# A change to a kernel

A Trainium2 kernel in raw Bass. Each change is traced through the code before it is run; then its result is given, and at the end why.

## The inputs

From the reference program:

~~~python
kernel_name = 'mk_adaln_ffn_d2_seqx_r4_dd6d52'
~~~

The reference program's inputs, by name, type and shape:

~~~text
x: float32 [128, 64, 1024]
cond_128: float32 [128, 128]
fside_S_0: float32 [64]
L0_cond_W0: float32 [128, 128]
L0_cond_b0: float32 [128]
L0_cond_W1: float32 [128, 128]
L0_cond_b1: float32 [128]
L0_cond_W2: float32 [128, 8]
L0_cond_b2: float32 [8]
L0_cond_weight: float32 [8, 64, 64, 1]
L0_cond_bias_k: float32 [8, 64]
L0_ffn_A: float32 [1024, 128]
L0_ffn_B: float32 [1024, 128]
L0_ffn_bias: float32 [1024]
L1_cond_weight: float32 [64, 16, 9]
L1_cond_c_weight: float32 [64, 128]
L1_ffn_W_up: float32 [1024, 1024]
L1_ffn_gate_w: float32 [4, 1024]
L1_ffn_expert_bias: float32 [4]
L1_ffn_lora_A: float32 [4, 8, 1024]
L1_ffn_lora_B: float32 [4, 1024, 8]
~~~

## The kernel

This version passes the check below. Parts that the changes do not touch are left out, as marked.

~~~python
import concourse.bass as bass
from concourse import mybir
from contextlib import ExitStack
NB = 128
C = 64
L = 1024
RK = 128
E = 4
R = 8
NG = 4
NS = 32
NT = 64
WC = 36 + L
CH = [(0, 292), (548, 512), (292, 256)]
OFF = [36, 0, 0]
SL = [(0, 2), (4, 8), (2, 4)]
XR = 6
YR = 3
def adaln_ffn(nc, xT, xP, mlp, wkx, Bd, Ad, biasP, ccT, fsX, Td, Wd, Ld, ebias, out):
    fp32 = mybir.dt.float32
    f32r = mybir.dt.float32r
    ALU = mybir.AluOpType
    ACT = mybir.ActivationFunctionType
    AX = mybir.AxisListType
    agbD = nc.dram_tensor("agb_scratch", (NB, C), fp32, kind="Internal").ap()
    aggD = nc.dram_tensor("agg_scratch", (NB, C, C), fp32, kind="Internal").ap()
    ctx = ExitStack()
    with ctx:
        place = {"": (nc.sbuf_base + 31) // 32 * 32}
        def sb(name, shape, dt=fp32):
            size = 4
            for n in shape[1:]:
                size *= n
            place[name] = place[""]
            place[""] += (size + 31) // 32 * 32
            assert place[""] <= nc.sbuf_usable_end, (name, place[""], nc.sbuf_usable_end)
            return nc.alloc_sbuf_tensor_at(name, shape, dt, offset=place[name])
        def over(name, base, shape, start=0, dt=fp32):
            return nc.alloc_sbuf_tensor_at(name, shape, dt, offset=place[base] + 4 * start)
# ... lines 40 to 42 left out
        Ah = sb("Ah", [128, 8, 128], f32r)
        Al = sb("Al", [128, 8, 128], f32r)
        Ar = over("Ar", "Al", [128, 8, 128])
        Bh = sb("Bh", [128, 8, RK], f32r)
        Bl = sb("Bl", [128, 8, RK], f32r)
        Br = over("Br", "Bl", [128, 8, RK])
        Th = sb("Th", [128, NG, 3, 128], f32r)
        Tl = sb("Tl", [128, NG, 3, 128], f32r)
        Tr = over("Tr", "Tl", [128, NG, 3, 128])
        Ls = sb("Ls", [99, L], f32r)
# ... lines 53 to 55 left out
        cbn = sb("cbn", [128, NS, 2])
        cb3 = sb("cb3", [128, NT, 3])
        gsB = sb("gsB", [128, 36])
        csB = sb("csB", [128, 1])
        fsB = sb("fsB", [128, 2])
# ... lines 61 to 67 left out
        agb = sb("agb", [128, 256])
# ... lines 69 to 71 left out
        x1 = sb("x1", [128, XR, 8, 129])
# ... lines 73 to 88 left out
        O = [ctx.enter_context(nc.psum_tensor(f"O{i}", [128, 512], fp32)) for i in range(3)]
        F = [ctx.enter_context(nc.psum_tensor(f"F{i}", [128, 512], fp32)) for i in range(5)]
# ... lines 91 to 107 left out
        agbs = small[:, 768:832]
        ats = over("ats", "Xh", [128, 24], 1024)
        atsT = over("atsT", "Xh", [24, 128], 1056, f32r)
        wkr = over("wkr", "yh", [24, C * C + C])
        wks = over("wks", "yh", [24, C * C + C], 0, f32r)
        wkh = over("wkh", "Wh", [24, C * C + C], 4 * WC, f32r)
        stage = over("stage", "x1", [128, C * C], 2 * 8 * 129)
        ccX = over("ccX", "yl", [128, 2, 4, 2, 4, 16], 1088)
        onesr = over("onesr", "yl", [128, 128], 2112, f32r)
        Lr = over("Lr", "Xh", [96, L], 1536)
        Xr2 = over("Xr2", "yl", [128, 8, 129], 2240)
        def sem(name):
            return ctx.enter_context(nc.semaphore(name))
        g_con, g_wk, g_cc = (sem(n) for n in ("g_con", "g_wk", "g_cc"))
        d_mlp, d_wk, d_b, d_a, d_bi, d_cc, d_fs, d_t, d_l, d_eb = (
            sem(n) for n in ("d_mlp", "d_wk", "d_b", "d_a", "d_bi", "d_cc", "d_fs", "d_t", "d_l", "d_eb"))
        d_w = [sem(f"d_w{k}") for k in range(8)]
        d_z, d_abw, d_gw, d_ag, d_gg, d_st = (
            sem(n) for n in ("d_z", "d_abw", "d_gw", "d_ag", "d_gg", "d_st"))
        d_x = [sem(f"d_x{j}") for j in range(XR)]
        d_rx = [sem(f"d_rx{q}") for q in range(2)]
        p_mlp, p_ag, p_agb, p_b, p_cb, p_ws = (sem(n) for n in ("p_mlp", "p_ag", "p_agb", "p_b", "p_cb", "p_ws"))
        p_u, p_tu, p_v, p_o, p_p, p_c, p_cc, p_zt, p_dl = (sem(n) for n in ("p_u", "p_tu", "p_v", "p_o", "p_p", "p_c", "p_cc", "p_zt", "p_dl"))
        a_mlp, a_wk, a_b, a_ag, a_a, a_t, a_l, a_w, a_ws = (sem(n) for n in ("a_mlp", "a_wk", "a_b", "a_ag", "a_a", "a_t", "a_l", "a_w", "a_ws"))
        a_txh, a_u, a_tu, a_vh, a_xs, a_bi, a_pc, a_yh, a_zt = (sem(n) for n in ("a_txh", "a_u", "a_tu", "a_vh", "a_xs", "a_bi", "a_pc", "a_yh", "a_zt"))
        v_mlp, v_wk, v_ag, v_agb, v_b, v_cs, v_a, v_t, v_cb, v_l, v_w, v_ws = (
            sem(n) for n in ("v_mlp", "v_wk", "v_ag", "v_agb", "v_b", "v_cs", "v_a", "v_t", "v_cb", "v_l", "v_w", "v_ws"))
        v_txl, v_v, v_vl, v_x1, v_d, v_xs, v_ty, v_yl, v_z, v_f = (sem(n) for n in ("v_txl", "v_v", "v_vl", "v_x1", "v_d", "v_xs", "v_ty", "v_yl", "v_z", "v_f"))
        AGB = (O[0], O[1], O[2], F[0], F[1], F[2], F[3], O[0])
        def wkc(j):
            return slice(1024 * j, 1024 * j + (1024 if j < 3 else 1088))
        def pbank(s, g):
            return O[1] if s == 0 and g % 2 == 1 else F[4]
        def raw(s, q):
            return Xr2 if s == 0 and q == 1 else Xr
        def x1_half(s, i):
            o = x1[:, (2 * s + i // 2) % XR]
            return o[:, 0:4, 1:129] if i % 2 == 0 else o[:, 4:8, 0:128]
        block = ctx.enter_context(nc.Block())
        @block.sync
        def _(sp):
            def load_xT(s):
                if s >= NS:
                    return
                if s > 0:
                    sp.wait_ge(p_u, s)
                sp.dma_start(xTr[:, :, :], xT[s]).then_inc(d_z, 16)
            def load_x(t):
                if t >= NT:
                    return
                if t >= XR:
                    sp.wait_ge(v_f, 3 * (t - XR) + 3)
                sp.dma_start(x1[:, t % XR], xP[t]).then_inc(d_x[t % XR], 16)
            def load_agb(s):
                if s >= NS:
                    return
                sp.wait_ge(v_v, s)
                src = agbD[4 * s:4 * s + 4, :].rearrange("(a b) o -> a (b o)", a=1).broadcast_to([128, 256])
                sp.dma_start(agb[:, :], src).then_inc(d_ag, 16)
            def load_agg(s):
                if s >= NS:
                    return
                sp.wait_ge(p_v, s)
                if s == 1:
                    for b in range(4):
                        h, t = b % 2, b // 2
                        sp.dma_start(agg[64 * h:64 * h + 64, t, 64 * h:64 * h + 64],
                                     stage[4 + b:5 + b, :].rearrange("p (i o) -> p i o", i=C)).then_inc(d_gg, 16)
                    return
                for h in range(2):
                    src = aggD[4 * s + h:4 * s + 4:2, :, :].rearrange("t i o -> i t o")
                    sp.dma_start(agg[64 * h:64 * h + 64, :, 64 * h:64 * h + 64], src).then_inc(d_gg, 16)
            def rx(s, q):
                if s >= NS:
                    return
                sp.wait_ge(v_x1, 4 * s + 2 * q + 2)
                if s > 0:
                    sp.wait_ge(v_xs, 2 * s + q)
                for g in range(2):
                    for b in range(4):
                        p0 = 64 * g + 16 * b
                        sp.dma_start(raw(s, q)[:, 4 * g + b, :], x1[p0:p0 + 16, (2 * s + q) % XR, :, :]).then_inc(d_rx[q], 16)
            def store(t):
                sp.wait_ge(v_f, 3 * t + 3)
                sp.dma_start(out[t], osb[:, :, :]).then_inc(d_st, 16)
            sp.dma_start(pack, mlp).then_inc(d_mlp, 16)
            sp.dma_start(wkr[:, :], wkx).then_inc(d_wk, 16)
            load_xT(0)
            sp.dma_start(Br[:, :, :], Bd).then_inc(d_b, 16)
            sp.dma_start(ccs, ccT).then_inc(d_cc, 16)
            sp.dma_start(fsB[:, :], fsX).then_inc(d_fs, 16)
            sp.dma_start(ebb[:, :], ebias.rearrange("(a n) -> a n", a=1).broadcast_to([128, E])).then_inc(d_eb, 16)
            sp.dma_start(Ar[:, :, :], Ad).then_inc(d_a, 16)
            sp.dma_start(Tr[:, :, 0:2, :], Td).then_inc(d_t, 16)
            sp.dma_start(biasb[:, :], biasP.rearrange("(o n) -> o n", o=1).broadcast_to([128, L])).then_inc(d_bi, 16)
            load_x(0)
            load_x(1)
            for k in range(8):
                sp.dma_start(Wr[:, k, :], Wd[:, k, :]).then_inc(d_w[k], 16)
            sp.dma_start(Lr[:, :], Ld).then_inc(d_l, 16)
            load_xT(1)
            load_agg(1)
            load_agb(1)
            rx(0, 0)
            sp.wait_ge(d_gw, 16)
            sp.wait_ge(d_gg, 128)
            load_x(2)
            load_x(3)
            load_xT(2)
            load_agg(2)
            load_agb(2)
            load_x(4)
            load_x(5)
            rx(1, 0)
            rx(1, 1)
            for it in range(NS):
                load_xT(it + 3)
                load_agg(it + 3)
                load_agb(it + 3)
                rx(it + 2, 0)
                store(2 * it)
                load_x(2 * it + 6)
                rx(it + 2, 1)
                store(2 * it + 1)
                load_x(2 * it + 7)
            sp.wait_ge(d_st, 16 * NT)
        @block.gpsimd
        def _(pool):
# ... lines 236 to 248 left out
            pool.tensor_copy(wkh[:, wkc(1)], wkr[:, wkc(1)]).then_inc(g_wk, 1)
            pool.memset(onesr[:, :].bitcast(fp32), 1.0).then_inc(g_con, 1)
            for i in range(E):
                pool.memset(wts[:, i:i + 1], float(E - i)).then_inc(g_con, 1)
# ... lines 253 to 258 left out
        def _(act):
            def copy(dst, src):
                return act.activation(dst, src, ACT.Copy)
            def txh(s):
                if s >= NS:
                    return
                act.wait_ge(d_z, 16 * (s + 1))
                copy(xTh[:, :, :], xTr[:, :, :]).then_inc(a_txh, 1)
            def ut(s):
                if s >= NS:
                    return
                act.wait_ge(p_u, s + 1)
                if s > 0:
                    act.wait_ge(v_vl, s)
                copy(u[:, :], F[4][:, 0:256]).then_inc(a_u, 1)
            def tuu(s):
                if s >= NS:
                    return
                act.wait_ge(p_tu, s + 1)
                copy(u[:, :], F[4][:, 0:256]).then_inc(a_tu, 1)
            def vhi(s):
                if s >= NS:
                    return
                act.wait_ge(v_v, s + 1)
                copy(vh[:, :, :, :, :].rearrange("p q g b n -> p b (q g) n"),
                     v[:, :].rearrange("p (b g n) -> p b g n", b=4, g=4)).then_inc(a_vh, 1)
            def bias(s):
                if s >= NS:
                    return
                for i in range(4):
                    if s == 0 and i == 0:
                        act.wait_ge(d_bi, 16)
                    if s == 0:
                        act.wait_ge((v_ag, a_ag)[(3 + i) % 2 == 0], (3 + i) // 2 + 1)
                    if s == 1:
                        act.wait_ge(v_ty, i + 1)
                    if s == 2:
                        act.wait_ge(v_x1, 4 + i + 1)
                    if s > 2:
                        act.wait_ge(v_ty, 4 * (s - 2) + i + 1)
                    copy(F[i][:, :], biasb[:, 512 * (i % 2):512 * (i % 2) + 512]).then_inc(a_bi, 1)
            def xs(s, q):
                if s >= NS:
                    return
                act.wait_ge(v_d, 2 * s + q + 1)
                copy(Xh[:, q, 2], raw(s, q)[:, :, 1:128:2])
                copy(Xh[:, q, 0:2], Xd[:, q, 0:2]).then_inc(a_xs, 1)
            def pc(s, g):
                if s >= NS:
                    return
                act.wait_ge(p_p, 4 * s + g + 1)
                if s == 0:
                    act.wait_ge(v_x1, g + 1)
                elif s + 1 < NS:
                    act.wait_ge(v_x1, 4 * (s + 1) + g + 1)
                else:
                    act.wait_ge(v_ty, 4 * (s - 1) + g + 1)
                copy(F[g][:, :].rearrange("p (b e i) -> p b e i", b=4, e=2),
                     pbank(s, g)[:, 0:256].rearrange("p (b i) -> p b i", b=4).unsqueeze(2).broadcast_to([128, 4, 2, 64])).then_inc(a_pc, 1)
            def ys(s, q):
                if s >= NS:
                    return
                t = 2 * s + q
                act.wait_ge(v_ty, 4 * s + 2 * q + 2)
                copy(yh[:, t % YR], yr[:, t % YR]).then_inc(a_yh, 1)
            def zt(t):
                act.wait_ge(p_zt, t + 1)
                copy(zst[:, :], O[2][0:99, 0:128]).then_inc(a_zt, 1)
            def evac(c):
                act.wait_ge(p_ag, c + 1)
                copy(stage[:, 512 * c:512 * c + 512], AGB[c][:, :]).then_inc(a_ag, 1)
            def w(k):
                act.wait_ge(d_w[k], 16)
                copy(Wh[:, k, :], Wr[:, k, :]).then_inc(a_w, 1)
            act.wait_ge(p_mlp, 1)
            act.activation(h1, F[4][:, 0:128], ACT.Gelu, bias=b0s).then_inc(a_mlp, 1)
            act.wait_ge(p_mlp, 2)
            act.activation(h2, F[4][:, 128:256], ACT.Gelu, bias=b1s).then_inc(a_mlp, 1)
            act.wait_ge(v_mlp, 2)
            act.activation(atn, att, ACT.Exp, bias=nmx, accum_out=ssum).then_inc(a_mlp, 1)
            act.wait_ge(d_wk, 16)
            copy(wkh[:, wkc(2)], wkr[:, wkc(2)]).then_inc(a_wk, 1)
            copy(wkh[:, wkc(3)], wkr[:, wkc(3)]).then_inc(a_wk, 1)
            act.wait_ge(d_b, 16)
            copy(Bh[:, :, :], Br[:, :, :]).then_inc(a_b, 1)
            txh(0)
            evac(0)
            evac(2)
            evac(4)
            evac(6)
            act.wait_ge(v_ag, 4)
            act.wait_ge(a_ag, 4)
            act.wait_ge(g_con, 6)
            for b in range(4):
                h, t = b % 2, b // 2
                act.dma_start(agg[64 * h:64 * h + 64, t, 64 * h:64 * h + 64],
                              stage[b:b + 1, :].rearrange("p (i o) -> p i o", i=C)).then_inc(d_gg, 16)
            act.wait_ge(v_agb, 1)
            act.dma_start(agbD, agbs).then_inc(d_abw, 16)
            act.wait_ge(d_a, 16)
            copy(Ah[:, :, :], Ar[:, :, :]).then_inc(a_a, 1)
            w(0)
            act.wait_ge(d_abw, 16)
            act.dma_start(agb[:, :], agbD[0:4, :].rearrange("(a b) o -> a (b o)", a=1).broadcast_to([128, 256])).then_inc(d_ag, 16)
            act.dma_start(aggD.rearrange("n i o -> n (i o)"), stage[:, :]).then_inc(d_gw, 16)
            act.wait_ge(v_t, 1)
            copy(Th[:, :, :, :], Tr[:, :, :, :]).then_inc(a_t, 1)
            w(1)
            ut(0)
            tuu(0)
            bias(0)
            w(2)
            w(3)
            vhi(0)
            act.wait_ge(v_wk, 4)
            for k in range(4, 8):
                w(k)
            act.wait_ge(p_cb, 2)
            act.wait_ge(d_abw, 16)
            act.wait_ge(v_x1, 4)
            for g in range(2):
                for b in range(4):
                    p0 = 64 * g + 16 * b
                    act.dma_start(raw(0, 1)[:, 4 * g + b, :], x1[p0:p0 + 16, 1, :, :]).then_inc(d_rx[1], 16)
            act.wait_ge(d_l, 16)
            copy(Ls[0:96, :], Lr[:, :]).then_inc(a_l, 1)
            txh(1)
            xs(0, 0)
            act.wait_ge(v_l, 1)
            xs(0, 1)
            for c in range(3):
                act.wait_ge(p_ws, c + 1)
                copy(Ls[96:99, 128 * SL[c][0]:128 * SL[c][1]], O[c][96:99, OFF[c]:CH[c][1]]).then_inc(a_ws, 1)
            ut(1)
            tuu(1)
            vhi(1)
            pc(0, 0)
            pc(0, 1)
            pc(0, 2)
            ys(0, 0)
            pc(0, 3)
            ys(0, 1)
            bias(1)
            txh(2)
            xs(1, 0)
            bias(2)
            for it in range(NS):
                ut(it + 2)
                tuu(it + 2)
                vhi(it + 2)
                xs(it + 1, 1)
                zt(2 * it)
                txh(it + 3)
                pc(it + 1, 0)
                pc(it + 1, 1)
                pc(it + 1, 2)
# ... lines 415 to 418 left out
                zt(2 * it + 1)
                bias(it + 3)
        @block.vector
        def _(dve):
            def txl(s, h):
                if s >= NS:
                    return
                dve.wait_ge(a_txh, s + 1)
                part = slice(4 * h, 4 * h + 4)
                dve.tensor_tensor(xTl[:, part, :], xTr[:, part, :], xTh[:, part, :].bitcast(fp32), ALU.subtract).then_inc(v_txl, 1)
            def vv(s):
                if s >= NS:
                    return
                dve.wait_ge(p_v, s + 1)
                dve.wait_ge(d_ag, 16 * (s + 1))
                if s == 0:
                    dve.wait_ge(v_cs, 1)
                else:
                    dve.wait_ge(v_vl, s)
                dve.scalar_tensor_tensor(out=v[:, :], in0=agb[:, :], scalar=csB[:, 0:1], in1=F[4][:, 0:256],
                                         op0=ALU.mult, op1=ALU.add).then_inc(v_v, 1)
            def vlo(s):
                if s >= NS:
                    return
                dve.wait_ge(a_vh, s + 1)
                dve.tensor_tensor(vl[:, :, :, :, :].rearrange("p q g b n -> p b (q g) n"),
                                  v[:, :].rearrange("p (b g n) -> p b g n", b=4, g=4),
                                  vh[:, :, :, :, :].bitcast(fp32).rearrange("p q g b n -> p b (q g) n"),
                                  ALU.subtract).then_inc(v_vl, 1)
            def addx(s, i):
                if s >= NS:
                    return
                if i % 2 == 0:
                    t = 2 * s + i // 2
                    dve.wait_ge(d_x[t % XR], 16 * (t // XR + 1))
                dve.wait_ge(p_o, 4 * s + i + 1)
                dst = x1_half(s, i)
                dve.tensor_tensor(dst, F[i][:, :].rearrange("p (c a) -> p c a", c=4), dst, ALU.add).then_inc(v_x1, 1)
            def xd(s, q):
                if s >= NS:
                    return
                dve.wait_ge(d_rx[q], 128 * (s + 1))
                if s > 0:
                    dve.wait_ge(p_c, 4 * (s - 1) + 2 * q + 2)
                x_ = raw(s, q)
                dve.tensor_tensor(Xd[:, q, 0], x_[:, :, 0:128:2], x_[:, :, 1:128:2], ALU.subtract)
                dve.tensor_tensor(Xd[:, q, 1], x_[:, :, 2:129:2], x_[:, :, 1:128:2], ALU.subtract).then_inc(v_d, 1)
            def xs(s, q):
                if s >= NS:
                    return
                dve.wait_ge(a_xs, 2 * s + q + 1)
                dve.tensor_tensor(Xl[:, q, 2], raw(s, q)[:, :, 1:128:2], Xh[:, q, 2].bitcast(fp32), ALU.subtract)
                dve.tensor_tensor(Xl[:, q, 0:2], Xd[:, q, 0:2], Xh[:, q, 0:2].bitcast(fp32), ALU.subtract).then_inc(v_xs, 1)
            def ty(s, g):
                if s >= NS:
                    return
                t = 2 * s + g // 2
                if g % 2 == 0 and t >= YR:
                    dve.wait_ge(p_cc, 3 * (t - YR) + 3)
                dve.wait_ge(p_c, 4 * s + g + 1)
                dve.transpose(yr[:, t % YR].rearrange("p (k r) (g b n) -> p g b k r n", r=2, g=2, b=4)[:, g % 2],
                              F[g][:, :].rearrange("p (b i) -> p b i", i=32)).then_inc(v_ty, 1)
            def ys(s, q):
                if s >= NS:
                    return
                t = 2 * s + q
                dve.wait_ge(a_yh, t + 1)
                dve.tensor_tensor(yl[:, t % YR], yr[:, t % YR], yh[:, t % YR].bitcast(fp32), ALU.subtract).then_inc(v_yl, 1)
            def zc(t):
                zz = zs[:, 0:96].rearrange("p (t n) -> p t n", t=3)
                dve.wait_ge(p_cc, 3 * t + 1)
                dve.scalar_tensor_tensor(out=zl[:, :], in0=gsB[:, :], scalar=cbn[:, t // 2, t % 2:t % 2 + 1], in1=O[0][:, 0:36],
                                         op0=ALU.mult, op1=ALU.add).then_inc(v_z, 1)
                if t > 0:
                    dve.wait_ge(p_zt, t)
                dve.tensor_copy(zs[:, 96:99].bitcast(f32r), cb3[:, t, :])
                dve.wait_ge(v_z, 8 * t + 1)
                dve.tensor_tensor(lg[:, :], zl[:, 0:4], ebb[:, :], ALU.add).then_inc(v_z, 1)
                dve.wait_ge(v_z, 8 * t + 2)
                dve.reduce_max(mx[:, :], lg[:, :], AX.X).then_inc(v_z, 1)
# ... lines 499 to 508 left out
                dve.wait_ge(v_z, 8 * t + 6)
                dve.tensor_copy(zz[:, 0::2, :].bitcast(f32r), zm[:, :].unsqueeze(1).broadcast_to([128, 2, 32])).then_inc(v_z, 1)
                dve.wait_ge(v_z, 8 * t + 7)
                dve.tensor_tensor(zz[:, 1, :].bitcast(f32r), zm[:, :], zz[:, 0, :], ALU.subtract).then_inc(v_z, 1)
            def f(t, c):
                lo, hi = SL[c]
                xs_ = x1[:, t % XR, lo:hi, 1:129] if c != 1 else x1[:, t % XR, lo:hi, 0:128]
                if c == 0 and t > 0:
                    dve.wait_ge(d_st, 16 * t)
                dve.wait_ge(p_dl, 3 * t + c + 1)
                dve.tensor_tensor(osb[:, lo:hi, :], O[c][:, OFF[c]:CH[c][1]].rearrange("p (c a) -> p c a", c=hi - lo), xs_,
                                  ALU.add).then_inc(v_f, 1)
            def evac(c):
                dve.wait_ge(p_ag, c + 1)
                dve.tensor_copy(stage[:, 512 * c:512 * c + 512], AGB[c][:, :]).then_inc(v_ag, 1)
            def w(k):
                dve.wait_ge(a_w, k + 1)
                dve.tensor_tensor(Wl[:, k, :], Wr[:, k, :], Wh[:, k, :].bitcast(fp32), ALU.subtract).then_inc(v_w, 1)
            dve.wait_ge(p_mlp, 3)
            dve.tensor_tensor(att, F[4][:, 384:392], b2s, ALU.add).then_inc(v_mlp, 1)
            dve.wait_ge(v_mlp, 1)
            dve.tensor_reduce(nmx, att, AX.X, ALU.max, negate=True).then_inc(v_mlp, 1)
            dve.wait_ge(a_mlp, 3)
            dve.reciprocal(rs, ssum).then_inc(v_mlp, 1)
            dve.wait_ge(v_mlp, 3)
            dve.tensor_scalar(att, atn, rs, None, ALU.mult).then_inc(v_mlp, 1)
            dve.wait_ge(v_mlp, 4)
            dve.tensor_copy(ats[:, 16:24].bitcast(f32r), att).then_inc(v_mlp, 1)
            dve.wait_ge(v_mlp, 5)
            dve.tensor_tensor(ats[:, 8:16].bitcast(f32r), ats[:, 16:24], att, ALU.subtract).then_inc(v_mlp, 1)
            dve.tensor_scalar(ats[:, 0:8].bitcast(f32r), ats[:, 16:24], -1.0, None, ALU.mult).then_inc(v_mlp, 1)
            dve.wait_ge(g_con, 5)
            for j in range(4):
                if j < 2:
                    dve.wait_ge(g_wk, j + 1)
                else:
                    dve.wait_ge(a_wk, j - 1)
                dve.scalar_tensor_tensor(out=wks[:, wkc(j)], in0=wkr[:, wkc(j)], scalar=low[0:24, 0:1], in1=wkh[:, wkc(j)].bitcast(fp32),
                                         op0=ALU.mult, op1=ALU.subtract).then_inc(v_wk, 1)
                if j == 0:
                    dve.wait_ge(p_mlp, 4)
                    dve.tensor_copy(atsT[:, :], O[0][0:24, 0:128]).then_inc(v_mlp, 1)
            evac(1)
            dve.wait_ge(a_b, 1)
            dve.tensor_tensor(Bl[:, :, :], Br[:, :, :], Bh[:, :, :].bitcast(fp32), ALU.subtract).then_inc(v_b, 1)
            evac(3)
            evac(5)
            evac(7)
            dve.wait_ge(p_agb, 1)
            dve.tensor_copy(agbs, F[4][:, 256:320]).then_inc(v_agb, 1)
            txl(0, 0)
            txl(0, 1)
            dve.wait_ge(a_a, 1)
            dve.tensor_tensor(Al[:, :, :], Ar[:, :, :], Ah[:, :, :].bitcast(fp32), ALU.subtract).then_inc(v_a, 1)
            dve.wait_ge(d_t, 16)
            dve.tensor_tensor(Tr[:, :, 2, :], Tr[:, :, 0, :], Tr[:, :, 1, :], ALU.add).then_inc(v_t, 1)
            dve.wait_ge(p_b, 1)
            dve.tensor_copy(csB[:, :], O[2][:, 64:65]).then_inc(v_cs, 1)
            w(0)
            dve.wait_ge(a_t, 1)
            dve.tensor_tensor(Tl[:, :, :, :], Tr[:, :, :, :], Th[:, :, :, :].bitcast(fp32), ALU.subtract).then_inc(v_t, 1)
            w(1)
            dve.wait_ge(d_fs, 16)
            dve.wait_ge(p_cb, 2)
            for q in range(2):
                dve.tensor_scalar(cbn[:, :, q], O[2][:, 32 * q:32 * q + 32], fsB[:, q:q + 1], None, ALU.add).then_inc(v_cb, 1)
            cbf = cbn[:, :, :].rearrange("p s q -> p (s q)")
            dve.wait_ge(v_cb, 2)
            dve.tensor_copy(cb3[:, :, 2].bitcast(f32r), cbf).then_inc(v_cb, 1)
            vv(0)
            w(2)
            vlo(0)
            w(3)
            addx(0, 0)
            addx(0, 1)
            addx(0, 2)
            addx(0, 3)
            for k in range(4, 8):
                w(k)
            dve.wait_ge(a_l, 1)
            dve.tensor_tensor(Ls[64:96, :], Lr[64:96, :], Ls[64:96, :].bitcast(fp32), ALU.subtract).then_inc(v_l, 1)
            xd(0, 0)
            xd(0, 1)
            xs(0, 0)
            xs(0, 1)
            txl(1, 0)
            txl(1, 1)
            dve.wait_ge(v_cb, 3)
            dve.tensor_tensor(cb3[:, :, 1].bitcast(f32r), cb3[:, :, 2], cbf, ALU.subtract).then_inc(v_cb, 1)
            dve.tensor_scalar(cb3[:, :, 0].bitcast(f32r), cb3[:, :, 2], -1.0, None, ALU.mult).then_inc(v_cb, 1)
            dve.wait_ge(a_ws, 1)
            dve.tensor_copy(gsB[:, :], O[0][:, 0:36]).then_inc(v_ws, 1)
            for c in range(3):
                lo, hi = 128 * SL[c][0], 128 * SL[c][1]
                dve.wait_ge(a_ws, c + 1)
                dve.scalar_tensor_tensor(out=Ls[96:99, lo:hi], in0=O[c][96:99, OFF[c]:CH[c][1]], scalar=low[96:99, 1:2],
                                         in1=Ls[96:99, lo:hi].bitcast(fp32), op0=ALU.mult, op1=ALU.subtract).then_inc(v_ws, 1)
            vv(1)
            vlo(1)
            ty(0, 0)
            ty(0, 1)
            ys(0, 0)
            ty(0, 2)
            ty(0, 3)
            ys(0, 1)
            for i in range(4):
                addx(1, i)
            xd(1, 0)
            txl(2, 0)
            txl(2, 1)
            xs(1, 0)
            dve.wait_ge(d_eb, 16)
            dve.wait_ge(v_cb, 5)
            for it in range(NS):
                t = 2 * it
                xd(it + 1, 1)
                zc(t)
                vv(it + 2)
                vlo(it + 2)
                xs(it + 1, 1)
                addx(it + 2, 0)
                addx(it + 2, 1)
                f(t, 0)
                addx(it + 2, 2)
                addx(it + 2, 3)
                f(t, 1)
# ... lines 635 to 643 left out
                zc(t + 1)
                xs(it + 2, 0)
                ys(it + 1, 1)
                f(t + 1, 0)
                f(t + 1, 1)
                f(t + 1, 2)
        @block.tensor
        def _(pe):
            def unit_u(s):
                if s >= NS:
                    return
                pe.wait_ge(v_txl, 2 * s + 2)
                if s == 0:
                    pe.wait_ge(v_b, 1)
                    pe.wait_ge(v_agb, 1)
                else:
                    pe.wait_ge(v_v, s)
                if s > 1:
                    pe.wait_ge(a_pc, 4 * (s - 1))
                for c in range(8):
                    pe.matmul(F[4][:, 0:256], Bh[:, c, :], xTh[:, c, :], start=c == 0, stop=False)
                    pe.matmul(F[4][:, 0:256], Bh[:, c, :], xTl[:, c, :], start=False, stop=False)
                    last = pe.matmul(F[4][:, 0:256], Bl[:, c, :], xTh[:, c, :], start=False, stop=c == 7)
                last.then_inc(p_u, 1)
            def unit_tu(s):
                if s >= NS:
                    return
                pe.wait_ge(a_u, s + 1)
                pe.transpose(F[4][:, 0:128], u[:, 0:128], ident[:, :])
                pe.transpose(F[4][:, 128:256], u[:, 128:256], ident[:, :]).then_inc(p_tu, 1)
            def unit_v(s):
                if s >= NS:
                    return
                pe.wait_ge(a_tu, s + 1)
                pe.wait_ge(d_gg, 32 * s + 64 + 32 * min(s, 1))
                pe.matmul(F[4][:, 0:128], u[:, 0:128], agg[:, 0, :], start=True, stop=True)
                pe.matmul(F[4][:, 128:256], u[:, 128:256], agg[:, 1, :], start=True, stop=True).then_inc(p_v, 1)
            def unit_o(s, i):
                if s >= NS:
                    return
                q, h = i // 2, i % 2
                if i == 0:
                    pe.wait_ge(v_vl, s + 1)
                if s == 0 and i == 0:
                    pe.wait_ge(v_a, 1)
                pe.wait_ge(a_bi, 4 * s + i + 1)
                for n_, (w, m) in enumerate(((vh, Ah), (vh, Al), (vl, Ah))):
                    last = pe.matmul(F[i][:, :], w[:, q].rearrange("p g b n -> p (g b n)"),
                                     m[:, 4 * h:4 * h + 4, :].rearrange("p c a -> p (c a)"), start=False, stop=n_ == 2,
                                     skip_group_check=True)
                last.then_inc(p_o, 1)
            def unit_p(s, g):
                if s >= NS:
                    return
                if g % 2 == 0:
                    pe.wait_ge(v_xs, 2 * s + g // 2 + 1)
                if s == 0 and g == 0:
                    pe.wait_ge(v_t, 2)
                if g == 0:
                    pe.wait_ge(v_v, min(s + 2, NS))
                elif s > 0:
                    pe.wait_ge(a_pc, 4 * s + g)
                elif g > 1:
                    pe.wait_ge(a_pc, g - 1)
                b0 = 4 * (g % 2)
                for n_, (w, m) in enumerate(((Th, Xh), (Tl, Xh), (Th, Xl))):
                    last = pe.matmul(pbank(s, g)[:, 0:256], w[:, g, 2, :], m[:, g // 2, 2, b0:b0 + 4, :].rearrange("p b i -> p (b i)"),
                                     start=n_ == 0, stop=n_ == 2)
                last.then_inc(p_p, 1)
            def unit_c(s, g):
                if s >= NS:
                    return
                pe.wait_ge(a_pc, 4 * s + g + 1)
                b0 = 4 * (g % 2)
                dst = F[g][:, :].rearrange("p (b e i) -> p e b i", b=4, e=2)
                for e in range(2):
                    for n_, (w, m) in enumerate(((Th, Xh), (Tl, Xh), (Th, Xl))):
                        last = pe.matmul(dst[:, e], w[:, g, e, :], m[:, g // 2, e, b0:b0 + 4, :],
                                         start=False, stop=n_ == 2, skip_group_check=True)
                last.then_inc(p_c, 1)
            def step_c(t, c, k):
                c0, w_ = CH[c]
# ... lines 726 to 736 left out
                if k == 7:
                    last.then_inc(p_cc, 1)
            def unit_zt(t):
                pe.wait_ge(v_z, 8 * t + 8)
                if t > 0:
                    pe.wait_ge(v_f, 3 * t)
                else:
                    pe.wait_ge(v_ws, 4)
                pe.transpose(O[2][0:99, 0:128], zs[:, :], ident[:, :]).then_inc(p_zt, 1)
            def unit_dl(t, c):
                if c == 0:
                    pe.wait_ge(a_zt, t + 1)
                if t == 0 and c == 0:
                    pe.wait_ge(v_l, 1)
                    pe.wait_ge(v_ws, 4)
                pe.matmul(O[c][:, OFF[c]:CH[c][1]], zst[:, :], Ls[:, 128 * SL[c][0]:128 * SL[c][1]], start=False, stop=True,
                          skip_group_check=True).then_inc(p_dl, 1)
            def agg_(c):
                pe.wait_ge(v_wk, c // 2 + 1)
                if c == 0:
                    pe.wait_ge(v_mlp, 8)
                if c == 7:
                    pe.wait_ge(a_ag, 1)
                pe.matmul(AGB[c][:, :], atsT[:, :], wks[:, 512 * c:512 * c + 512], start=True, stop=True).then_inc(p_ag, 1)
            def wsum(c):
                c0, w_ = CH[c]
                for k in range(8):
                    if c == 0:
                        pe.wait_ge(v_w, k + 1)
                    pe.matmul(O[c][:, 0:w_], onesr[:, :], Wh[:, k, c0:c0 + w_], start=k == 0, stop=False)
                    last = pe.matmul(O[c][:, 0:w_], onesr[:, :], Wl[:, k, c0:c0 + w_], start=False, stop=k == 7)
                last.then_inc(p_ws, 1)
            pe.wait_ge(d_mlp, 16)
            pe.matmul(F[4][:, 0:128], W0s, condT, start=True, stop=True).then_inc(p_mlp, 1)
            pe.wait_ge(a_mlp, 1)
            pe.matmul(F[4][:, 128:256], W1s, h1, start=True, stop=True).then_inc(p_mlp, 1)
            pe.wait_ge(a_mlp, 2)
            pe.matmul(F[4][:, 384:392], h2, W2s, start=True, stop=True).then_inc(p_mlp, 1)
            pe.wait_ge(g_con, 3)
            pe.wait_ge(v_mlp, 7)
            pe.transpose(O[0][0:24, 0:128], ats[:, :], ident[:, :]).then_inc(p_mlp, 1)
            for c in range(8):
                agg_(c)
            pe.matmul(F[4][:, 256:320], atsT[:, :], wks[:, 4096:4160], start=True, stop=True).then_inc(p_agb, 1)
            pe.wait_ge(a_ag, 2)
            pe.wait_ge(v_b, 1)
            pe.wait_ge(g_con, 7)
            for c in range(8):
                pe.matmul(O[2][:, 64:66], Bh[:, c, :], onesr[:, 0:2], start=c == 0, stop=False)
                last = pe.matmul(O[2][:, 64:66], Bl[:, c, :], onesr[:, 0:2], start=False, stop=c == 7)
            last.then_inc(p_b, 1)
            unit_u(0)
            unit_tu(0)
            pe.wait_ge(g_cc, 5)
            pe.wait_ge(v_cs, 1)
            for q in range(2):
                for b in range(4):
                    last = pe.matmul(O[2][:, 32 * q:32 * q + 32], ccX[:, q, b].rearrange("p g b n -> p (g b n)"),
                                     condT[:, b:128:4], start=b == 0, stop=b == 3)
                last.then_inc(p_cb, 1)
            unit_v(0)
            for i in range(4):
                unit_o(0, i)
            wsum(0)
            wsum(1)
            wsum(2)
            unit_u(1)
            unit_tu(1)
            unit_v(1)
            pe.wait_ge(v_ws, 3)
            unit_p(0, 0)
            unit_p(0, 1)
            unit_c(0, 0)
            unit_p(0, 2)
            unit_c(0, 1)
            unit_p(0, 3)
            unit_c(0, 2)
            unit_c(0, 3)
            for i in range(4):
                unit_o(1, i)
            for it in range(NS):
# ... lines 818 to 840 left out
_INS = ['x', 'cond_128', 'fside_S_0', 'L0_cond_W0', 'L0_cond_b0', 'L0_cond_W1', 'L0_cond_b1', 'L0_cond_W2', 'L0_cond_b2',
# ... lines 842 to 872 left out
def kernel(**inputs):
# ... lines 874 to 879 left out
    for name, a in laid_out(_np, *[_np.asarray(inputs[n]) for n in _INS]).items():
        a = _np.ascontiguousarray(a)
        arrays[f"in_{name}_dram"] = a
        args.append(nc.dram_tensor(f"in_{name}_dram", a.shape, _mybir.dt.from_np(a.dtype), kind="ExternalInput").ap())
    o = nc.dram_tensor("out_0_dram", (NT, 128, 8, 128), _mybir.dt.float32, kind="ExternalOutput").ap()
# ... lines 885 to 890 left out
~~~

## The check

Each version is built for the chip and then run in the instruction-level simulator with its race detector on. The run must end, and the outputs must be finite and agree with the reference within bounds. A version can fail by a data race, a semaphore race, a deadlock, NaN or inf, wrong values, a read of memory that it has not written, or a refusal by the build. The simulator fills memory that was never written with NaN and refuses most reads of bytes that still belong to an earlier tile.

## Change 1, to the kernel above

~~~diff
--- before.py
+++ after.py
@@ -126,7 +126,7 @@
             sem(n) for n in ("d_z", "d_abw", "d_gw", "d_ag", "d_gg", "d_st"))
         d_x = [sem(f"d_x{j}") for j in range(XR)]
         d_rx = [sem(f"d_rx{q}") for q in range(2)]
-        p_mlp, p_ag, p_agb, p_b, p_cb, p_ws = (sem(n) for n in ("p_mlp", "p_ag", "p_agb", "p_b", "p_cb", "p_ws"))
+        p_mlp, p_ag, p_agb, p_cb, p_ws = (sem(n) for n in ("p_mlp", "p_ag", "p_agb", "p_cb", "p_ws"))
         p_u, p_tu, p_v, p_o, p_p, p_c, p_cc, p_zt, p_dl = (sem(n) for n in ("p_u", "p_tu", "p_v", "p_o", "p_p", "p_c", "p_cc", "p_zt", "p_dl"))
         a_mlp, a_wk, a_b, a_ag, a_a, a_t, a_l, a_w, a_ws = (sem(n) for n in ("a_mlp", "a_wk", "a_b", "a_ag", "a_a", "a_t", "a_l", "a_w", "a_ws"))
         a_txh, a_u, a_tu, a_vh, a_xs, a_bi, a_pc, a_yh, a_zt = (sem(n) for n in ("a_txh", "a_u", "a_tu", "a_vh", "a_xs", "a_bi", "a_pc", "a_yh", "a_zt"))
@@ -162,6 +162,8 @@
                 if s >= NS:
                     return
                 sp.wait_ge(v_v, s)
+                if s == 1:
+                    sp.wait_ge(d_abw, 16)
                 src = agbD[4 * s:4 * s + 4, :].rearrange("(a b) o -> a (b o)", a=1).broadcast_to([128, 256])
                 sp.dma_start(agb[:, :], src).then_inc(d_ag, 16)
             def load_agg(s):
@@ -209,11 +211,12 @@
             load_agg(1)
             load_agb(1)
             rx(0, 0)
+            rx(0, 1)
+            load_xT(2)
             sp.wait_ge(d_gw, 16)
             sp.wait_ge(d_gg, 128)
             load_x(2)
             load_x(3)
-            load_xT(2)
             load_agg(2)
             load_agb(2)
             load_x(4)
@@ -289,7 +292,10 @@
                     if s == 0 and i == 0:
                         act.wait_ge(d_bi, 16)
                     if s == 0:
-                        act.wait_ge((v_ag, a_ag)[(3 + i) % 2 == 0], (3 + i) // 2 + 1)
+                        if i == 0:
+                            act.wait_ge(v_ag, 2)
+                        else:
+                            act.wait_ge(a_ag, i + 2)
                     if s == 1:
                         act.wait_ge(v_ty, i + 1)
                     if s == 2:
@@ -342,64 +348,56 @@
             act.wait_ge(d_b, 16)
             copy(Bh[:, :, :], Br[:, :, :]).then_inc(a_b, 1)
             txh(0)
-            evac(0)
-            evac(2)
-            evac(4)
-            evac(6)
-            act.wait_ge(v_ag, 4)
-            act.wait_ge(a_ag, 4)
+            for c in (0, 2, 4, 5, 6, 7):
+                evac(c)
+            act.wait_ge(v_ag, 2)
+            act.wait_ge(a_ag, 6)
             act.wait_ge(g_con, 6)
             for b in range(4):
                 h, t = b % 2, b // 2
                 act.dma_start(agg[64 * h:64 * h + 64, t, 64 * h:64 * h + 64],
                               stage[b:b + 1, :].rearrange("p (i o) -> p i o", i=C)).then_inc(d_gg, 16)
+            act.wait_ge(d_a, 16)
+            copy(Ah[:, :, :], Ar[:, :, :]).then_inc(a_a, 1)
+            bias(0)
+            ut(0)
             act.wait_ge(v_agb, 1)
             act.dma_start(agbD, agbs).then_inc(d_abw, 16)
-            act.wait_ge(d_a, 16)
-            copy(Ah[:, :, :], Ar[:, :, :]).then_inc(a_a, 1)
+            tuu(0)
             w(0)
-            act.wait_ge(d_abw, 16)
-            act.dma_start(agb[:, :], agbD[0:4, :].rearrange("(a b) o -> a (b o)", a=1).broadcast_to([128, 256])).then_inc(d_ag, 16)
+            vhi(0)
             act.dma_start(aggD.rearrange("n i o -> n (i o)"), stage[:, :]).then_inc(d_gw, 16)
             act.wait_ge(v_t, 1)
             copy(Th[:, :, :, :], Tr[:, :, :, :]).then_inc(a_t, 1)
-            w(1)
-            ut(0)
-            tuu(0)
-            bias(0)
-            w(2)
-            w(3)
-            vhi(0)
+            for k in range(1, 4):
+                w(k)
             act.wait_ge(v_wk, 4)
-            for k in range(4, 8):
-                w(k)
+            w(4)
+            w(5)
+            txh(1)
+            w(6)
+            w(7)
+            act.wait_ge(d_l, 16)
+            copy(Ls[0:96, :], Lr[:, :]).then_inc(a_l, 1)
             act.wait_ge(p_cb, 2)
             act.wait_ge(d_abw, 16)
-            act.wait_ge(v_x1, 4)
-            for g in range(2):
-                for b in range(4):
-                    p0 = 64 * g + 16 * b
-                    act.dma_start(raw(0, 1)[:, 4 * g + b, :], x1[p0:p0 + 16, 1, :, :]).then_inc(d_rx[1], 16)
-            act.wait_ge(d_l, 16)
-            copy(Ls[0:96, :], Lr[:, :]).then_inc(a_l, 1)
-            txh(1)
             xs(0, 0)
+            ut(1)
+            tuu(1)
+            vhi(1)
             act.wait_ge(v_l, 1)
             xs(0, 1)
             for c in range(3):
                 act.wait_ge(p_ws, c + 1)
                 copy(Ls[96:99, 128 * SL[c][0]:128 * SL[c][1]], O[c][96:99, OFF[c]:CH[c][1]]).then_inc(a_ws, 1)
-            ut(1)
-            tuu(1)
-            vhi(1)
             pc(0, 0)
             pc(0, 1)
             pc(0, 2)
             ys(0, 0)
             pc(0, 3)
+            txh(2)
             ys(0, 1)
             bias(1)
-            txh(2)
             xs(1, 0)
             bias(2)
             for it in range(NS):
@@ -430,7 +428,8 @@
                 if s >= NS:
                     return
                 dve.wait_ge(p_v, s + 1)
-                dve.wait_ge(d_ag, 16 * (s + 1))
+                if s > 0:
+                    dve.wait_ge(d_ag, 16 * s)
                 if s == 0:
                     dve.wait_ge(v_cs, 1)
                 else:
@@ -552,50 +551,52 @@
             dve.wait_ge(a_b, 1)
             dve.tensor_tensor(Bl[:, :, :], Br[:, :, :], Bh[:, :, :].bitcast(fp32), ALU.subtract).then_inc(v_b, 1)
             evac(3)
-            evac(5)
-            evac(7)
-            dve.wait_ge(p_agb, 1)
-            dve.tensor_copy(agbs, F[4][:, 256:320]).then_inc(v_agb, 1)
             txl(0, 0)
             txl(0, 1)
+            dve.wait_ge(p_agb, 2)
+            dve.tensor_copy(agbs, O[1][:, 0:64]).then_inc(v_agb, 1)
+            dve.tensor_copy(agb[:, :], F[4][:, 256:512]).then_inc(v_agb, 1)
+            dve.wait_ge(d_t, 16)
+            dve.tensor_tensor(Tr[:, :, 2, :], Tr[:, :, 0, :], Tr[:, :, 1, :], ALU.add).then_inc(v_t, 1)
+            dve.wait_ge(d_fs, 16)
+            dve.wait_ge(p_cb, 2)
+            dve.tensor_copy(csB[:, :], O[2][:, 64:65]).then_inc(v_cs, 1)
+            for q in range(2):
+                dve.tensor_scalar(cbn[:, :, q], O[2][:, 32 * q:32 * q + 32], fsB[:, q:q + 1], None, ALU.add).then_inc(v_cb, 1)
             dve.wait_ge(a_a, 1)
             dve.tensor_tensor(Al[:, :, :], Ar[:, :, :], Ah[:, :, :].bitcast(fp32), ALU.subtract).then_inc(v_a, 1)
-            dve.wait_ge(d_t, 16)
-            dve.tensor_tensor(Tr[:, :, 2, :], Tr[:, :, 0, :], Tr[:, :, 1, :], ALU.add).then_inc(v_t, 1)
-            dve.wait_ge(p_b, 1)
-            dve.tensor_copy(csB[:, :], O[2][:, 64:65]).then_inc(v_cs, 1)
-            w(0)
-            dve.wait_ge(a_t, 1)
-            dve.tensor_tensor(Tl[:, :, :, :], Tr[:, :, :, :], Th[:, :, :, :].bitcast(fp32), ALU.subtract).then_inc(v_t, 1)
-            w(1)
-            dve.wait_ge(d_fs, 16)
-            dve.wait_ge(p_cb, 2)
-            for q in range(2):
-                dve.tensor_scalar(cbn[:, :, q], O[2][:, 32 * q:32 * q + 32], fsB[:, q:q + 1], None, ALU.add).then_inc(v_cb, 1)
             cbf = cbn[:, :, :].rearrange("p s q -> p (s q)")
             dve.wait_ge(v_cb, 2)
             dve.tensor_copy(cb3[:, :, 2].bitcast(f32r), cbf).then_inc(v_cb, 1)
+            w(0)
             vv(0)
-            w(2)
-            vlo(0)
-            w(3)
-            addx(0, 0)
-            addx(0, 1)
-            addx(0, 2)
-            addx(0, 3)
-            for k in range(4, 8):
-                w(k)
-            dve.wait_ge(a_l, 1)
-            dve.tensor_tensor(Ls[64:96, :], Lr[64:96, :], Ls[64:96, :].bitcast(fp32), ALU.subtract).then_inc(v_l, 1)
-            xd(0, 0)
-            xd(0, 1)
-            xs(0, 0)
-            xs(0, 1)
-            txl(1, 0)
-            txl(1, 1)
             dve.wait_ge(v_cb, 3)
             dve.tensor_tensor(cb3[:, :, 1].bitcast(f32r), cb3[:, :, 2], cbf, ALU.subtract).then_inc(v_cb, 1)
             dve.tensor_scalar(cb3[:, :, 0].bitcast(f32r), cb3[:, :, 2], -1.0, None, ALU.mult).then_inc(v_cb, 1)
+            vlo(0)
+            dve.wait_ge(a_t, 1)
+            dve.tensor_tensor(Tl[:, :, :, :], Tr[:, :, :, :], Th[:, :, :, :].bitcast(fp32), ALU.subtract).then_inc(v_t, 1)
+            addx(0, 0)
+            addx(0, 1)
+            w(1)
+            addx(0, 2)
+            addx(0, 3)
+            w(2)
+            w(3)
+            w(4)
+            w(5)
+            txl(1, 0)
+            txl(1, 1)
+            w(6)
+            w(7)
+            xd(0, 0)
+            dve.wait_ge(a_l, 1)
+            dve.tensor_tensor(Ls[64:96, :], Lr[64:96, :], Ls[64:96, :].bitcast(fp32), ALU.subtract).then_inc(v_l, 1)
+            xs(0, 0)
+            vv(1)
+            vlo(1)
+            xd(0, 1)
+            xs(0, 1)
             dve.wait_ge(a_ws, 1)
             dve.tensor_copy(gsB[:, :], O[0][:, 0:36]).then_inc(v_ws, 1)
             for c in range(3):
@@ -603,19 +604,17 @@
                 dve.wait_ge(a_ws, c + 1)
                 dve.scalar_tensor_tensor(out=Ls[96:99, lo:hi], in0=O[c][96:99, OFF[c]:CH[c][1]], scalar=low[96:99, 1:2],
                                          in1=Ls[96:99, lo:hi].bitcast(fp32), op0=ALU.mult, op1=ALU.subtract).then_inc(v_ws, 1)
-            vv(1)
-            vlo(1)
             ty(0, 0)
             ty(0, 1)
             ys(0, 0)
             ty(0, 2)
             ty(0, 3)
+            txl(2, 0)
+            txl(2, 1)
             ys(0, 1)
             for i in range(4):
                 addx(1, i)
             xd(1, 0)
-            txl(2, 0)
-            txl(2, 1)
             xs(1, 0)
             dve.wait_ge(d_eb, 16)
             dve.wait_ge(v_cb, 5)
@@ -777,32 +776,35 @@
             pe.transpose(O[0][0:24, 0:128], ats[:, :], ident[:, :]).then_inc(p_mlp, 1)
             for c in range(8):
                 agg_(c)
-            pe.matmul(F[4][:, 256:320], atsT[:, :], wks[:, 4096:4160], start=True, stop=True).then_inc(p_agb, 1)
+            pe.wait_ge(v_ag, 1)
+            pe.matmul(O[1][:, 0:64], atsT[:, :], wks[:, 4096:4160], start=True, stop=True).then_inc(p_agb, 1)
+            for b in range(4):
+                last = pe.matmul(F[4][:, 256 + 64 * b:320 + 64 * b], atsT[:, b:b + 1].broadcast_to([24, 128]), wks[:, 4096:4160],
+                                 start=True, stop=True)
+            last.then_inc(p_agb, 1)
             pe.wait_ge(a_ag, 2)
             pe.wait_ge(v_b, 1)
             pe.wait_ge(g_con, 7)
             for c in range(8):
                 pe.matmul(O[2][:, 64:66], Bh[:, c, :], onesr[:, 0:2], start=c == 0, stop=False)
-                last = pe.matmul(O[2][:, 64:66], Bl[:, c, :], onesr[:, 0:2], start=False, stop=c == 7)
-            last.then_inc(p_b, 1)
-            unit_u(0)
-            unit_tu(0)
+                pe.matmul(O[2][:, 64:66], Bl[:, c, :], onesr[:, 0:2], start=False, stop=c == 7)
             pe.wait_ge(g_cc, 5)
-            pe.wait_ge(v_cs, 1)
             for q in range(2):
                 for b in range(4):
                     last = pe.matmul(O[2][:, 32 * q:32 * q + 32], ccX[:, q, b].rearrange("p g b n -> p (g b n)"),
                                      condT[:, b:128:4], start=b == 0, stop=b == 3)
                 last.then_inc(p_cb, 1)
+            unit_u(0)
+            unit_tu(0)
             unit_v(0)
             for i in range(4):
                 unit_o(0, i)
+            unit_u(1)
+            unit_tu(1)
+            unit_v(1)
             wsum(0)
             wsum(1)
             wsum(2)
-            unit_u(1)
-            unit_tu(1)
-            unit_v(1)
             pe.wait_ge(v_ws, 3)
             unit_p(0, 0)
             unit_p(0, 1)
~~~

### Trace

1. Hunks in order.
 - Semaphores: `p_b` is dropped.
 - SP: `load_agb(1)` also waits `d_abw` 16. `rx(0, 1)` moves here from ACT, and `load_xT(2)` moves up.
 - `bias(0)`: its waits on F[0..3] are renumbered.
 - ACT start: evac of chunks 0, 2, 4, 5, 6, 7. `bias(0)`, `ut(0)`, `tuu(0)`, `vhi(0)` and `txh(1)` are reordered, and the DMA into `agb` goes.
 - `vv`: `d_ag` is waited as 16*s, and not at all for s = 0.
 - DVE start: `txl(0, ·)` now precedes the agb copies. `agbs` comes from O[1], and a new copy fills `agb` from F[4][:, 256:512]. csB waits `p_cb`. The w, xd, vv and txl calls are reordered.
 - PE start: `p_agb` goes to O[1] and then to F[4], with a broadcast stationary operand. The `v_cs` wait goes. u, tu and wsum are reordered.

2. `p_b`: its printed increment, wait and declaration are all removed. csB now waits `p_cb` 2. The column-64 group is complete before the two `p_cb` groups start in O[2] columns 0:64. By the Trainium skill's PSUM page, a `first_mm` clears bits and not data, so column 64 keeps its value. No PE write to O[2] overlaps the csB or cbn reads: the next is wsum(2), behind wsum(0)'s `v_w` waits, and those increments come later on DVE. This closes.

3. Evac counts. DVE evacuates chunks 1 and 3, so `v_ag` ends at 2; ACT does 0, 2, 4, 5, 6, 7, so `a_ag` ends at 6. `bias(0)`: F[0] held chunk 3 (`v_ag` 2), F[1] chunk 4 (`a_ag` 3), F[2] chunk 5 (4), F[3] chunk 6 (5). The code waits `i + 2` = 3, 4, 5. O[0] for chunk 7 waits `a_ag` 1, O[1] for agbs waits `v_ag` 1 (chunk 1), and O[2] waits `a_ag` 2 (chunks 0 and 2). All agree.

4. New matmuls. `atsT[:, b:b + 1].broadcast_to([24, 128])` is 24 partitions by a step-0 free dimension of 128, the stationary operand; the moving operand is `wks[:, 4096:4160]`. The output [128, 64] holds row b of agb on every partition, and columns 256 + 64b match the old `(b o)` layout. `agb` is [128, 256], so the shapes fit. Each `start=True` group is a single matmul, so clearing its neighbours' bits harms no sum.

5. Who reads `agb` first? `vv(0)` does, on DVE. Its `v_cs` 1 wait is met by an instruction that follows the agb copy in the DVE queue, which is FIFO by the skill, so the write is behind it. For s = 1, `load_agb(1)` is now the first `d_ag` increment, so 16*1 is right; it waits `v_v` 1, so it does not overwrite what `vv(0)` reads. It reads agbD after `d_abw` 16. Closed.

6. Bank F[4]. DVE runs `dve.tensor_copy(agbs, O[1][:, 0:64])` with `v_agb` to 1, then `dve.tensor_copy(agb[:, :], F[4][:, 256:512])` with `v_agb` to 2. What keeps PE's next write to F[4] behind the second copy? That write is `unit_u(0)`, `F[4][:, 0:256]`, which waits `v_txl` 2, `v_b` 1 and `v_agb` 1. `unit_u` is unchanged by the diff.
 - `v_agb` 1 is met by the copy from O[1], which does not touch F[4].
 - `v_txl` 2 comes from `txl(0, 1)`, now placed before both copies, so it orders nothing. In the old order the txl calls followed the copy out of F[4].
 - `v_b` is earlier still.

7. Does any other PE wait reach past the copy? Between `p_agb` 2 and `unit_u(0)` PE waits `a_ag` 2, `v_b` 1, `g_con` 7 and `g_cc` 5. The removed `v_cs` 1 wait would have helped, because csB follows the copy on DVE. `a_ag` 2 comes from ACT evacs independent of the copy. `g_con` and `g_cc` come from Pool; some Pool lines are left out, but the diff does not alter them, and no printed Pool line waits on DVE's copy. ACT's `v_agb` 1 wait also covers only the first copy. No printed edge orders the second copy before `unit_u(0)`.

8. Do disjoint columns save it? The copy covers columns 256:512 and the matmul 0:256, all 128 partitions, one 2 KiB bank. The Trainium skill's PSUM page says TensorE writing and VectorE reading the same bank and quadrant collide even at disjoint columns, and asks for a guard by bank. The old `v_agb` 1 wait guarded exactly such a disjoint pair (256:320 against 0:256). The 24 small matmuls between give time but no order.

9. Deadlock, by the new order. ACT reaches `ut(0)`, which needs `p_u` 1; PE needs `v_agb` 1, which needs only `p_agb`. `unit_v(0)` needs `d_gg` 64, from ACT DMAs issued before `ut(0)`. `vv(0)` needs `a_a`, `p_cb` and `a_w` 1; ACT's `w(0)` precedes `vhi(0)`. `Tl` needs `a_t` 1 after `vlo(0)`; ACT copies Th after `vhi(0)`, when `v_t` is already 1. `txl(1)` follows `w(5)` on DVE, and `txh(1)` follows `w(5)` on ACT. `unit_v(1)` needs `d_gg` 128 from `load_agg(1)`. SP's `load_xT(2)` needs `p_u` 2; `unit_u(1)` depends on `txl(1)`, not on later SP work. `xs(0, 0)` precedes `ut(1)` on ACT and `vv(1)` on DVE. `wsum` follows `unit_v(1)`, after which `a_ws` is met. No cycle.

10. `rx(0, 1)` on SP writes Xr2, which starts in yl at 2240. It waits `v_x1` 4, which implies `p_o` and so the completed `p_cb` matmuls; SP has already waited `d_abw`. It sends eight DMAs, 128 on `d_rx[1]`, as `xd(0, 1)` expects. Xh q = 0 stops at float 1536, where Lr begins; `xs(0, 1)` still waits `v_l`. O[1] for `unit_p(0, 1)` is free behind `v_ws` 3. These close. The placements of xTl and `small` are left out and not judged.

11. Ranking. The one fault found is the unordered bank pair in steps 6 to 8: DVE's read of F[4][:, 256:512] against `unit_u(0)`'s write to F[4]. It is met early, before any output, and would be reported as a data race if the detector judges by order rather than elapsed time. The remaining doubt is that the actual timing may separate the two accesses.

Verdict before the run: it fails with a data race (chance of passing: 14 in 100).

### Result

The version failed with a data race.

~~~text
PsumBankConflict: PSUM bank conflict (core 0): PE WRITE(F4) and the earlier DVE READ(F4) both use PSUM bank 7, partitions 0-31, and nothing orders them: the earlier instruction is DVE instruction #19 and engine PE is only synchronized with DVE instructions through #18.
Prior Instruction I-2750 : DVE TensorCopy out=[dt.float32@agb_77_set:[[256, 128], [1, 256]]] in=[dt.float32@F4_set+256:[[512, 128], [1, 256]]]  update:S[v_agb]++1
Current Instruction I-5985 :  PE Matmult wait:S[v_agb]>=1 out=[dt.float32@F4_set:[[512, 128], [1, 256]]] in=[dt.float32r@xTh_73_set:[[2048, 128], [1, 256]], dt.float32r@Bh_55_set:[[1024, 128], [1, 128]]] start_tensor_calc=True stop_tensor_calc=False tile_size=(128, 128) tile_position=(0, 0) 
~~~

## Trying a fix

Steps 6 to 8 found it. I-2750 is the `agb` copy out of F[4], DVE instruction #19; I-5985 is the first matmul of `unit_u(0)`, whose `v_agb` 1 reaches only #18, the `agbs` copy. The repair here counts the second increment; raising this wait guards the write itself.

~~~diff
--- before.py
+++ after.py
@@ -655,5 +655,5 @@
                 if s == 0:
                     pe.wait_ge(v_b, 1)
-                    pe.wait_ge(v_agb, 1)
+                    pe.wait_ge(v_agb, 2)
                 else:
                     pe.wait_ge(v_v, s)
~~~

`v_agb` reaches 2 only when the `agb` copy has finished, so the bank is free for `unit_u(0)`. That copy needs `p_agb` 2, which PE gives before this wait, so no cycle arises. ACT's `v_agb` 1 still suffices for `agbs`; the second increment follows the first on DVE. The remaining risk is a later fault that the early stop hid, most likely in tiles whose placement is left out. Chance of passing: 85 in 100.

The patched version passed the check.

The run confirms that `pe.wait_ge(v_agb, 2)` removes the reported conflict and that no later fault stops the simulator; the patched version was not run on a chip. It cures the fault: only the possible overlap of `unit_u(0)` with the `agb` copy goes, and the change's new order stays. The same wait before the `O[2]` groups would also serve, but would hold those matmuls back without need.

## Why change 1 failed

The Trainium skill's PSUM page decides the case: guard by bank and quadrant, not by address. Before the change the single `v_agb` increment was the F[4] copy itself, so 1 was enough.

A chip is exposed if the accesses overlap, with `PSUM_COLLISION` and wrong reads possible. The 24 small matmuls issued between may separate them in time, but nothing guarantees it. Not run.

The trace in hindsight. Step 6 decided it by asking which copy satisfies `v_agb` 1; steps 7 and 8 ruled out other edges and the disjoint-column excuse.

Step 7 is false in "The removed `v_cs` 1 wait would have helped": it formerly stood after `unit_u(0)`, and if kept before the `p_cb` groups it would wait on csB, which now waits `p_cb` 2 from those same later groups, a deadlock.

Recounted and sound: `a_ag` 3, 4, 5; `d_gg` 64 and 128; `d_rx` 128; 24 matmuls.

The patched version's pass settles the deadlock and placement doubts for the simulator only. Step 7's Pool claim and step 10's placements touched left-out lines; both said so.

To carry over. When a change adds a second increment to a semaphore and moves the guarded access to it, recount every wait on that semaphore, and check whether reordered calls still supply the order they once gave.
